# Two channel-mix feed-forward blocks around a Mamba selective-scan layer

A Trainium2 kernel in raw Bass, and a series of changes to it. Each change is traced through the code, then its result is given.

The sequence is cut into chunks of `T` = 128 tokens for two batch rows at a time, and `body(it, pair)` overlaps the scan of chunk `it` with front work on later chunks and back work on earlier ones. The scan takes `NSTEP` = 32 steps, two channel halves of 16 states each. In every step the pool engine writes `h` (a ring of 4 slots) in `products`, the scalar engine writes exponentials into PSUM `decay`, the vector engine scans in place in `h`, the scalar engine copies the last column into `state`, the vector engine multiplies the slot by its row of `bc_all` in `weigh`, and the tensor engine adds it into `y_acc` in `sum_g`. Column 0 of each `decay` segment stays zero, and the carried state is added to column 0 of `h` instead. Semaphores with cumulative counts (`dbx_done`, `decay_done`, `scan_done`, `saved`, `mult_done`, `g_summed`) order the engines.

## The inputs

The reference program's inputs, by name, type and shape:

~~~text
L0_attn_x: float32 [4, 2048, 512]
L0_attn_ln_w: float32 [512]
L0_attn_ln_b: float32 [512]
L0_attn_W_in: float32 [2048, 512]
L0_attn_W_conv: float32 [1024, 4]
L0_attn_b_conv: float32 [1024]
L0_attn_W_xproj: float32 [64, 1024]
L0_attn_W_dt: float32 [1024, 32]
L0_attn_b_dt: float32 [1024]
L0_attn_A_log: float32 [1024, 16]
L0_attn_D_skip: float32 [1024]
L0_attn_W_out: float32 [512, 1024]
L0_ffn_W_r: float32 [512, 512]
L0_ffn_W_k: float32 [512, 512]
L0_ffn_W_v: float32 [512, 512]
L0_ffn_mu_r: float32 [512]
L0_ffn_mu_k: float32 [512]
~~~

## The kernel

This version passes the check below. Parts that the changes do not touch are left out, as marked.

~~~python
from contextlib import ExitStack
import concourse.bass as bass
from concourse import mybir
ALU = mybir.AluOpType
ACT = mybir.ActivationFunctionType
F32 = mybir.dt.float32
I32 = mybir.dt.int32
P = 128
T = 128
SEG = T + 1
EPS = 1e-5
RSQRT_GUESS = 1597463007.0
NEWTON = 3
class Marks:
    def __init__(self, sem, names):
        self.sem, self.names = sem, names.split() if isinstance(names, str) else names
        assert len(set(self.names)) == len(self.names)
    def at(self, chunk, name):
        return chunk * len(self.names) + (self.names.index(name) + 1)
def due(value):
    return not isinstance(value, int) or value > 0
def build(nc, x, mu_r, mu_k, w_r, w_k, w_v, ln_w, ln_b, w_in, w_conv, b_conv, w_x, w_dt, b_dt,
          a_log, d_skip, w_out, out):
    BATCHES, L, D = x.shape
    E, NS = a_log.shape
    R = w_dt.shape[0]
    KC = w_conv.shape[1]
    B = 2
    PAIRS = BATCHES // B
    NCH = L // T * PAIRS
    W = B * T
    CT, ET = D // P, E // P
    HT = ET // 2
    TB = W // P
    NSTEP = 2 * NS
    XR = R + 2 * NS
    NEXP, NSTT = NSTEP * HT, NSTEP * TB
    RING = 4
    SLOTS_BC = 4
    KEEP = 2
    DBANKS = 2
    SAVE = DBANKS // 2
    BANKS = 4
    assert TB == 2 and CT == 4 and HT == 4 and T == P and PAIRS == 2 and R == 32 and NS == 16 and XR == 64
    with ExitStack() as ctx:
        def sb(name, shape, dt=F32):
            return ctx.enter_context(nc.sbuf_tensor(name, shape, dt))
        def ps(name, shape):
            return ctx.enter_context(nc.psum_tensor(name, shape, F32))
        def sem(name):
            return ctx.enter_context(nc.semaphore(name))
        y_acc = ps("y_acc", [P, TB, 512])
        decay = ps("decay", [P, DBANKS, 2, B, T])
        mm = ps("mm", [P, BANKS, 512])
        wr_sb, wk_sb, wv_sb = (sb(n, [P, CT, D]) for n in ("wr_sb", "wk_sb", "wv_sb"))
        win_sb = sb("win_sb", [P, CT, 2 * E])
# ... lines 57 to 84 left out
        delta = sb("delta", [P, 2, HT, W])
        u = sb("u", [P, 2, HT, W])
        bc_all = sb("bc_all", [P, SLOTS_BC, 2, W])
        h = sb("h", [P, RING, HT, B, T])
        carry = sb("carry", [P, 2, NS, HT, B])
        state = sb("state", [P, PAIRS, NSTEP, HT, B])
        y_rows = sb("y_rows", [P, TB, 512])
        bc_dram = nc.dram_tensor("bc_scratch", (NCH, 2 * NS * W), F32).ap()
        v_loaded = sem("v_loaded")
        wk_loaded, wr_loaded, wv_loaded = sem("wk_loaded"), sem("wr_loaded"), sem("wv_loaded")
        win_loaded, wx_loaded = sem("win_loaded"), sem("wx_loaded")
        wdt_loaded, wout_loaded = sem("wdt_loaded"), sem("wout_loaded")
        x_loaded, out_stored = sem("x_loaded"), sem("out_stored")
        bc_stored = sem("bc_stored")
        bc_loaded = [sem(f"bc_loaded{i}") for i in range(SLOTS_BC)]
        init_pool, init_dve, init_act = sem("init_pool"), sem("init_dve"), sem("init_act")
        passed_sp, passed_dve, passed_pool = sem("passed_sp"), sem("passed_dve"), sem("passed_pool")
        decay_done = sem("decay_done")
        dbx_done = sem("dbx_done")
        scan_done = sem("scan_done")
        saved = sem("saved")
        mult_done = sem("mult_done")
        g_summed = sem("g_summed")
        newton = ["guess"] + [f"{q}{i}" for i in range(NEWTON) for q in ("yy", "vyy", "half", "y")]
        f_pe = [Marks(sem(f"ffn{i}_pe"), "T0 T1 k0 k1 r0 r1 v0 v1") for i in range(2)]
        f_act = [Marks(sem(f"ffn{i}_act"), "ln0 ln1 xn0 xn1 lead last pk0 pk1 pk2 pk3 "
                       "pr0 pr1 pr2 pr3 rel0 sq0 rel1 sq1 th0 th1") for i in range(2)]
        f_dve = [Marks(sem(f"ffn{i}_dve"), "st0 st1 mv0 mv1 xk0 xk1 xk2 xk3 xr0 xr1 xr2 xr3 g0 g1"
                       + " o0 o1" * (i == 0)) for i in range(2)]
        f_pool = [Marks(sem(f"ffn{i}_pool"), ["v"] + newton + ["mean", "shift"] + ["o"] * (i == 1))
                  for i in range(2)]
        m_pe = Marks(sem("mamba_pe"), "T0 T1 xs0 xs1 xs2 xs3 xp")
        m_act = Marks(sem("mamba_act"), "xn0 xn1 xn2 xn3 raw0 lead0 last0 tapa0 tapb0 "
                      "raw1 lead1 last1 tapa1 tapb1 th0 th1 raw2 lead2 last2 tapa2 tapb2 "
# ... lines 119 to 135 left out
        GROUPS = [("f0T0", 1, f_act[0], "xn0"), ("f0T1", 1, f_act[0], "xn1"),
# ... lines 137 to 152 left out
        SLOTS = -(-len(GROUPS) // BANKS) * BANKS
        NUMBER = {g[0]: n for n, g in enumerate(GROUPS)}
        def bank(group):
            return mm[:, NUMBER[group] % BANKS, :]
        def bank_free(it, group):
            n = NUMBER[group] - BANKS
            while True:
                if n < 0:
                    n, it = n + SLOTS, it - 1
                if n < len(GROUPS):
                    _, off, marks, name = GROUPS[n]
                    if not isinstance(it, int) or 0 <= it + off < NCH:
                        return marks.sem, marks.at(it + off, name)
                if it < -2:
                    return None
                n -= BANKS
        def soft(hf):
            return u[:, 0, :, :].rearrange("p e w -> p (e w)") if hf == 0 else \
                ffn_row[1][:, :, :].rearrange("p b d -> p (b d)")
        def mix(i, q):
            return ffn_mix[i if q == 1 else 1 - i]
        def col3(t):
            return t.rearrange("p (b t) -> p b t", b=B)
        def fcol(i, ct, lo):
            return ffn_col[i][:, ct, :].rearrange("p (b s) -> p b s", b=B)[:, :, lo:lo + T]
        def run(body, eng):
            for it in (-2, -1, 0, 1):
                body(it, it % PAIRS)
            with eng.Fori(1, NCH // PAIRS - 1) as turn:
                for pair in range(PAIRS):
                    body(turn * PAIRS + pair, pair)
            for it in (NCH - 2, NCH - 1, NCH, NCH + 1):
                body(it, it % PAIRS)
        def has(it, off):
            return not isinstance(it, int) or 0 <= it + off < NCH
        block = ctx.enter_context(nc.Block())
        @block.sync
        def _(sp):
            def rows_of(dram, k, pair, tb):
                return dram[B * pair + tb, bass.ds((k - pair) * (T // PAIRS), T), :]
            def load_x(k, pair):
                if due(count := m_pool.at(k - 1, "res")):
                    sp.wait_ge(m_pool.sem, count)
                    sp.sem_inc(passed_sp, 1)
                if due(count := m_dve.at(k - 1, "ln1")):
                    sp.wait_ge(m_dve.sem, count)
                    sp.sem_inc(passed_sp, 1)
                for tb in range(TB):
                    sp.dma_start(xin[:, tb, :], rows_of(x, k, pair, tb)).then_inc(x_loaded, 16)
            for i, v in ((0, mu_r), (1, mu_k), (4, ln_w), (5, ln_b)):
                sp.dma_start(vec[:, i, :], v).then_inc(v_loaded, 16)
            for i, v in ((0, b_conv), (1, b_dt), (2, d_skip)):
                sp.dma_start(evec[:, i, :], v).then_inc(v_loaded, 16)
            sp.dma_start(conv_sb[:, :, :], w_conv.rearrange("(t p) k -> p t k", p=P)).then_inc(v_loaded, 16)
            sp.dma_start(neg_a[:, :, :], a_log.rearrange("(t p) n -> p t n", p=P)).then_inc(v_loaded, 16)
            load_x(0, 0)
            for dst, src, loaded in ((wk_sb, w_k, wk_loaded), (wr_sb, w_r, wr_loaded),
                                     (wv_sb, w_v, wv_loaded), (win_sb, w_in, win_loaded),
                                     (wx_sb, w_x, wx_loaded)):
                sp.dma_start(dst[:, :, :], src.rearrange("(t p) n -> p t n", p=P)).then_inc(loaded, 16)
            sp.wait_ge(init_pool, 2)
            sp.dma_start(wdt_sb[0:R, :], w_dt).then_inc(wdt_loaded, 16)
            sp.dma_start(wout_sb[:, :, :], w_out.rearrange("(t p) n -> p t n", p=P)).then_inc(wout_loaded, 16)
            def load_bc(k, j):
                if j < SLOTS_BC:
                    if due(count := 16 * (k + 1)):
                        sp.wait_ge(bc_stored, count)
                        sp.sem_inc(passed_sp, 1)
                if due(count := 2 * NSTEP * k + 2 * (j - SLOTS_BC + 1)):
                    sp.wait_ge(dbx_done, count)
                    sp.sem_inc(passed_sp, 1)
                if due(count := NSTEP * k + (j - SLOTS_BC + 1)):
                    sp.wait_ge(mult_done, count)
                    sp.sem_inc(passed_sp, 1)
                row = bc_dram[bass.ds(k, 1), :].rearrange("o (q n w) -> o q n w", q=2, n=NS)[:, :, j % NS, :]
                sp.dma_start(bc_all[:, j % SLOTS_BC, :, :],
                             row.broadcast_to([P, 2, W])).then_inc(bc_loaded[j % SLOTS_BC], 16)
            def body(it, pair):
                if has(it, -2):
                    sp.wait_ge(f_pool[1].sem, f_pool[1].at(it - 2, "o"))
                    sp.sem_inc(passed_sp, 1)
                    for tb in range(TB):
                        sp.dma_start(rows_of(out, it - 2, pair, tb), xout[:, tb, :]).then_inc(out_stored, 16)
                if has(it, 0):
                    for j in range(3, 22):
                        load_bc(it, j)
                if has(it, 2) and has(it, 1):
                    load_x(it + 2, pair)
                if has(it, 0):
                    for j in range(22, NSTEP):
                        load_bc(it, j)
                if has(it, 1):
                    sp.wait_ge(m_act.sem, m_act.at(it + 1, "xp"))
                    sp.sem_inc(passed_sp, 1)
                    sp.dma_start(bc_dram[bass.ds(it + 1, 1), :].rearrange("o (n w) -> (o n) w", n=2 * NS),
                                 xdbl[R:XR, :]).then_inc(bc_stored, 16)
                    load_bc(it + 1, 0)
                    load_bc(it + 1, 1)
                    load_bc(it + 1, 2)
            run(body, sp)
            sp.wait_ge(out_stored, 16 * TB * NCH)
        @block.tensor
        def _(pe):
            pe.wait_ge(init_pool, 3)
            def first(it):
                return isinstance(it, int) and it < 2
# ... lines 259 to 269 left out
            def ffn_turn(it, i, k):
                pe.wait_ge(f_act[i].sem, f_act[i].at(k, "ln1"))
                turn_rows(it, f"f{i}", ffn_row[i], f_pe[i])
            def ffn_r(it, i, k, tb):
                pe.wait_ge(f_dve[i].sem, f_dve[i].at(k, "xr3"))
                if free := bank_free(it, f"f{i}r{tb}"):
                    pe.wait_ge(*free)
                if first(it):
                    pe.wait_ge(wr_loaded, 16)
                for ct in range(CT):
                    last = pe.matmul(bank(f"f{i}r{tb}"), mix(i, 0)[:, ct, tb * P:(tb + 1) * P],
                                     wr_sb[:, ct, :], start=ct == 0, stop=ct == CT - 1)
                last.then_inc(f_pe[i].sem, 1)
# ... lines 283 to 295 left out
            def ffn_v(it, i, k, tb):
                pe.wait_ge(f_act[i].sem, f_act[i].at(k, "sq1"))
                if free := bank_free(it, f"f{i}v{tb}"):
                    pe.wait_ge(*free)
                if first(it):
                    pe.wait_ge(wv_loaded, 16)
                for ct in range(CT):
                    last = pe.matmul(bank(f"f{i}v{tb}"), ffn_col[i][:, ct, tb * P:(tb + 1) * P],
                                     wv_sb[:, ct, :], start=ct == 0, stop=ct == CT - 1)
                last.then_inc(f_pe[i].sem, 1)
            def mamba_turn(it, k):
                pe.wait_ge(m_dve.sem, m_dve.at(k, "in1"))
                turn_rows(it, "m", ffn_row[0], m_pe)
# ... lines 309 to 319 left out
            def xs(it, k, j, pair):
                pe.wait_ge(m_act.sem, m_act.at(k, "xn3"))
                project(it, f"xs{j}", 2 * j * P, m_pe, pair)
            def z(it, j, pair):
                project(it, f"z{j}", E + 2 * j * P, z_pe, pair)
# ... lines 325 to 348 left out
            def sum_skip(k, hf):
                pe.wait_ge(h_act.sem, h_act.at(k, f"dd{hf}"))
                for tb in range(TB):
                    if due(count := y_act.at(k - 1 + hf, f"y{'ab'[tb]}{1 - hf}")):
                        pe.wait_ge(y_act.sem, count)
                    for e in range(HT):
                        last = pe.matmul(y_acc[:, tb, e * P:(e + 1) * P], ffn_mix[1][:, e, tb * P:(tb + 1) * P],
                                         ident[:, :], start=e == 0, stop=False, is_transpose=True,
                                         skip_group_check=True)
                    last.then_inc(h_pe.sem, 1)
# ... lines 359 to 370 left out
            def out_proj(it, k, tb, part):
# ... lines 372 to 374 left out
                        pe.wait_ge(*free)
                if first(it):
                    pe.wait_ge(wout_loaded, 16)
                gated, half = ((u[:, 1, :, :], 1), (ffn_col[1], 0))[part]
                for e in range(HT):
                    last = pe.matmul(bank(f"o{tb}"), gated[:, e, tb * P:(tb + 1) * P],
                                     wout_sb[:, HT * half + e, :], start=part == 0 and e == 0,
                                     stop=part == 1 and e == HT - 1)
                if part == 1 or tb == 1:
                    last.then_inc(y_pe.sem, 1)
            def sum_g(it, s):
                n = s % NS
                if due(count := NSTEP * it + s + 1):
                    pe.wait_ge(mult_done, count)
                for tb in range(TB):
                    for e in range(HT):
                        last = pe.matmul(y_acc[:, tb, e * P:(e + 1) * P], h[:, s % RING, e, tb, :],
                                         ident[:, :], start=False, stop=n == NS - 1, is_transpose=True,
                                         skip_group_check=True)
                last.then_inc(g_summed, 1)
            def body(it, pair):
                scan, front, back = has(it, 0), has(it, 1), has(it, -1)
                f, b = it + 1, it - 1
                for s in range(NSTEP):
                    if s == 0:
                        if back:
                            sum_g(b, NSTEP - 1)
                    elif scan and s % NS not in (1, 2):
                        sum_g(it, s - 1)
                    if front and s == 0:
                        ffn_turn(it, 0, f)
                    if scan and s == 0:
                        z(it, 0, pair)
                    if back and s == 5:
# ... lines 409 to 458 left out
        def _(act):
# ... lines 460 to 522 left out
            def ffn_tanh(i, k, tb):
                act.wait_ge(f_pe[i].sem, f_pe[i].at(k, f"r{tb}"))
                act.activation(ffn_row[i][:, tb, :], bank(f"f{i}r{tb}"), ACT.Tanh,
                               scale=0.5).then_inc(f_act[i].sem, 1)
            def ffn_relu2(i, k, j):
                act.wait_ge(f_pe[i].sem, f_pe[i].at(k, f"k{j}"))
                act.wait_ge(f_dve[i].sem, f_dve[i].at(k, "xr3"))
                o = ffn_col[i][:, 2 * j:2 * j + 2, 0:W]
                act.activation(o, bank(f"f{i}k{j}").rearrange("p (c w) -> p c w", c=2),
                               ACT.Relu).then_inc(f_act[i].sem, 1)
                act.wait_ge(f_act[i].sem, f_act[i].at(k, f"rel{j}"))
                act.activation(o, o, ACT.Square, scale=0.5).then_inc(f_act[i].sem, 1)
            def mamba_columns(k, pair):
                if due(count := z_pe.at(k - 2, "3")):
                    act.wait_ge(z_pe.sem, count)
                for ct in range(CT):
                    if ct % 2 == 0:
                        act.wait_ge(m_pe.sem, m_pe.at(k, f"T{ct // 2}"))
                    act.activation(xn_col[:, pair, ct, :], bank(f"mT{ct // 2}")[:, (ct % 2) * W:(ct % 2 + 1) * W],
                                   ACT.Identity, scale=vec[:, 4, ct:ct + 1],
                                   bias=vec[:, 5, ct:ct + 1]).then_inc(m_act.sem, 1)
# ... lines 544 to 569 left out
            def conv_tanh(k, j):
                act.wait_ge(m_dve.sem, m_dve.at(k, f"c2b{j}"))
                if j >= 2:
                    act.wait_ge(m_dve.sem, m_dve.at(k, f"silu{j - 2}"))
                elif due(count := m_dve.at(k - 1, f"silu{j + 2}")):
                    act.wait_ge(m_dve.sem, count)
                act.activation(ffn_row[0][:, j % 2, :], xc2[:, 2 * j:2 * j + 2, :].rearrange("p c w -> p (c w)"),
                               ACT.Tanh, scale=0.5).then_inc(m_act.sem, 1)
            def x_rows(k):
                act.wait_ge(m_pe.sem, m_pe.at(k, "xp"))
                if due(count := h_pe.at(k - 1, "dt1_1")):
                    act.wait_ge(h_pe.sem, count)
                if due(count := 16 * k):
                    act.wait_ge(bc_stored, count)
                act.activation(xdbl[0:XR, :], bank("xp")[0:XR, 0:W], ACT.Copy,
                               scale=xscale[:, 0:1]).then_inc(m_act.sem, 1)
            def softplus_x(k, hf, j):
                if j == 0:
                    if due(count := NEXP * (k - 1) + NEXP // 2 * (hf + 1)):
                        act.wait_ge(decay_done, count)
                act.wait_ge(h_pe.sem, h_pe.at(k, f"dt{hf}_{j}"))
                for e in (2 * j, 2 * j + 1):
                    act.activation(delta[:, hf, e, :], bank(f"dt{hf}_{j}")[:, (e % 2) * W:(e % 2 + 1) * W],
                                   ACT.Identity,
                                   bias=evec[:, 1, HT * hf + e:HT * hf + e + 1]).then_inc(h_act.sem, 1)
            def softplus_exp(k, hf):
                if hf == 0:
                    if due(count := 2 * NSTEP * (k - 1) + NSTEP):
                        act.wait_ge(dbx_done, count)
                else:
                    if due(count := f_pool[1].at(k - 2, "o")):
# ... lines 601 to 608 left out
            def softplus_ln(k, hf):
                act.wait_ge(h_act.sem, h_act.at(k, f"exp{hf}"))
                act.activation(soft(hf), soft(hf), ACT.Ln, bias=1.0).then_inc(h_act.sem, 1)
# ... lines 612 to 626 left out
            def keep_y(k, hf):
                if due(count := NSTEP * k + NS * (hf + 1)):
                    act.wait_ge(g_summed, count)
                if due(count := y_pe.at(k - 1 + hf, f"T{3 - 2 * hf}")):
                    act.wait_ge(y_pe.sem, count)
                for tb in range(TB):
                    act.activation(y_rows[:, tb, :], y_acc[:, tb, :], ACT.Copy).then_inc(y_act.sem, 1)
            def gate_tanh(k, j):
                act.wait_ge(z_pe.sem, z_pe.at(k, f"{j}"))
                if due(count := y_dve.at(k - 1, f"g{j}")):
                    act.wait_ge(y_dve.sem, count)
                act.activation(gate[:, 2 * j:2 * j + 2, :].rearrange("p c w -> p (c w)"), bank(f"z{j}"),
                               ACT.Tanh, scale=0.5).then_inc(z_act.sem, 1)
            def first_decay(k, hf):
                act.wait_ge(h_pool.sem, h_pool.at(k, f"xa{hf}"))
                c = carry[:, hf, :, :, :].rearrange("p n e b -> p (n e b)")
                act.activation(c, c, ACT.Exp).then_inc(h_act.sem, 1)
            def decays(it, s, j):
                hf, n = divmod(s, NS)
                q = 2 * s + j
                if j == 0:
                    act.wait_ge(h_dve.sem, h_dve.at(it, f"delta{hf}"))
                if due(count := 2 * NSTEP * it + q - DBANKS + 1):
                    act.wait_ge(scan_done, count)
                for e in (2 * j, 2 * j + 1):
                    act.activation(decay[:, q % DBANKS, e % 2, :, 1:T], col3(delta[:, hf, e, :])[:, :, 1:T], ACT.Exp,
                                   scale=neg_a[:, HT * hf + e, n:n + 1]).then_inc(decay_done, 1)
            def save(it, s, pair):
                if due(count := 2 * (NSTEP * it + s + 1)):
                    act.wait_ge(scan_done, count)
                act.activation(state[:, pair, s, :, :], h[:, s % RING, :, :, T - 1], ACT.Copy).then_inc(saved, 1)
            def body(it, pair):
                scan, front, back, ahead = has(it, 0), has(it, 1), has(it, -1), has(it, 2)
                f, b = it + 1, it - 1
                other = (pair + 1) % PAIRS
                for s in range(NSTEP):
                    if scan:
                        decays(it, s, 0)
                        decays(it, s, 1)
                    if s < SAVE:
                        if back:
                            save(b, NSTEP - SAVE + s, other)
                    elif scan:
                        save(it, s - SAVE, pair)
                    if back and s == 2:
                        gate_tanh(b, 3)
                    if back and s == KEEP:
                        keep_y(b, 1)
                    if scan and s == NS + KEEP:
# ... lines 676 to 751 left out
        def _(dve):
            dve.memset(decay[:, :, :, :, :], 0.0).then_inc(init_dve, 1)
            dve.wait_ge(v_loaded, 16 * 9)
            dve.tensor_scalar(vec[:, 2:4, :], vec[:, 0:2, :], -1.0, 1.0, ALU.mult,
                              ALU.add).then_inc(init_dve, 1)
            dve.tensor_scalar(evec[:, 3, :], evec[:, 2, :], 0.5, None, ALU.mult).then_inc(init_dve, 1)
            dve.wait_ge(init_dve, 3)
            def norm_stats(q, marks, k, src):
                for tb in range(TB):
                    dve.bn_stats(stats[q][:, tb, :], src[:, tb, :]).then_inc(marks.sem, 1)
                for tb in range(TB):
                    dve.wait_ge(marks.sem, marks.at(k, f"st{tb}"))
                    dve.sem_inc(passed_dve, 1)
                    dve.bn_aggr(mv[q][:, tb, :], stats[q][:, tb, :]).then_inc(marks.sem, 1)
            def normalise(q, pool_marks, marks, k, src, dst, r0):
                dve.wait_ge(pool_marks.sem, pool_marks.at(k, f"y{NEWTON - 1}"))
                for tb in range(TB):
                    dve.tensor_scalar(dst[:, tb, :], src[:, tb, :], mv[q][:, tb, 0:1],
                                      rs[q][:, r0 + tb:r0 + tb + 1], ALU.subtract,
                                      ALU.mult).then_inc(marks.sem, 1)
            def ffn_stats(i, k, src):
                if due(count := f_pool[i].at(k - 1, "mean")):
                    dve.wait_ge(f_pool[i].sem, count)
                norm_stats(i, f_dve[i], k, src)
            def ffn_mix_in(i, k, q):
                for ct in range(CT):
                    dve.wait_ge(f_act[i].sem, f_act[i].at(k, f"{'pr' if q == 0 else 'pk'}{ct}"))
                    m = col3(mix(i, q)[:, ct, :])
                    dve.scalar_tensor_tensor(out=m, in0=fcol(i, ct, 1), scalar=vec[:, q, ct:ct + 1],
                                             in1=m, op0=ALU.mult, op1=ALU.add).then_inc(f_dve[i].sem, 1)
            def ffn_gate(i, k, tb):
                dve.wait_ge(f_pe[i].sem, f_pe[i].at(k, f"v{tb}"))
                dve.wait_ge(f_act[i].sem, f_act[i].at(k, f"th{tb}"))
                g = ffn_row[i][:, tb, :]
                dve.scalar_tensor_tensor(out=g, in0=g, scalar=1.0, in1=bank(f"f{i}v{tb}"), op0=ALU.add,
                                         op1=ALU.mult).then_inc(f_dve[i].sem, 1)
            def ffn_add(k, tb):
                dve.wait_ge(f_dve[0].sem, f_dve[0].at(k, f"g{tb}"))
                dve.tensor_tensor(xin[:, tb, :], ffn_row[0][:, tb, :], xin[:, tb, :],
                                  ALU.add).then_inc(f_dve[0].sem, 1)
            def mamba_inner(k):
                normalise(2, m_pool, m_dve, k, xin, ffn_row[0], TB)
            def mamba_outer(k, pair):
                if due(count := y_dve.at(k - 2, "x1")):
                    dve.wait_ge(y_dve.sem, count)
                normalise(2, m_pool, m_dve, k, xin, res[:, pair, :, :], 0)
            def conv_taps(k, j):
                for q in range(KC - 1):
                    for c in range(2):
                        et = 2 * j + c
                        if q == 0:
                            dve.wait_ge(m_act.sem, m_act.at(k, f"tap{'ab'[c]}{j}"))
                        else:
                            dve.wait_ge(m_dve.sem, m_dve.at(k, f"c{q - 1}{'ab'[c]}{j}"))
                        o = col3(xc2[:, et, :])
                        dve.scalar_tensor_tensor(out=o, in0=xs_pad[:, j % 2, c, :, q:q + T],
                                                 scalar=conv_sb[:, et, q:q + 1], in1=o, op0=ALU.mult,
                                                 op1=ALU.add).then_inc(m_dve.sem, 1)
            def conv_silu(k, j):
                dve.wait_ge(m_act.sem, m_act.at(k, f"th{j}"))
                o = xc2[:, 2 * j:2 * j + 2, :].rearrange("p c w -> p (c w)")
                dve.scalar_tensor_tensor(out=o, in0=ffn_row[0][:, j % 2, :], scalar=1.0, in1=o, op0=ALU.add,
                                         op1=ALU.mult).then_inc(m_dve.sem, 1)
            def softplus_sum(k, hf):
                dve.wait_ge(h_act.sem, h_act.at(k, f"ln{hf}"))
                d = delta[:, hf, :, :].rearrange("p e w -> p (e w)")
                dve.scalar_tensor_tensor(out=d, in0=d, scalar=0.0,
                                         in1=soft(hf), op0=ALU.max,
                                         op1=ALU.add).then_inc(h_dve.sem, 1)
            def gate_silu(k, j):
                dve.wait_ge(z_act.sem, z_act.at(k, f"{j}"))
                g = gate[:, 2 * j:2 * j + 2, :].rearrange("p c w -> p (c w)")
                dve.scalar_tensor_tensor(out=g, in0=g, scalar=1.0, in1=bank(f"z{j}"), op0=ALU.add,
                                         op1=ALU.mult).then_inc(z_dve.sem, 1)
            def gate_y(k, j):
                dve.wait_ge(y_pe.sem, y_pe.at(k, f"T{j}"))
                dve.wait_ge(z_dve.sem, z_dve.at(k, f"{j}"))
                if j < 2:
                    if due(count := f_pe[1].at(k - 1, "v1")):
                        dve.wait_ge(f_pe[1].sem, count)
                    o = ffn_col[1][:, 2 * j:2 * j + 2, 0:W]
                else:
                    if due(count := 2 * NSTEP * (k + 1)):
                        dve.wait_ge(dbx_done, count)
                    o = u[:, 1, 2 * j - HT:2 * j - HT + 2, :]
                dve.tensor_tensor(o, gate[:, 2 * j:2 * j + 2, :],
                                  bank(f"YT{j}").rearrange("p (c w) -> p c w", c=2),
                                  ALU.mult).then_inc(y_dve.sem, 1)
            def out_add(k, tb, pair):
                dve.wait_ge(y_pe.sem, y_pe.at(k, f"o{tb}"))
                dve.wait_ge(m_pool.sem, m_pool.at(k, "res"))
                if due(count := 16 * TB * k):
                    dve.wait_ge(out_stored, count)
                dve.scalar_tensor_tensor(out=xout[:, tb, :], in0=bank(f"o{tb}"), scalar=0.5,
                                         in1=res[:, pair, tb, :], op0=ALU.mult,
                                         op1=ALU.add).then_inc(y_dve.sem, 1)
            def scan(it, s, j):
                q = 2 * s + j
                if j == 0:
                    if due(count := 2 * NSTEP * it + 2 * s + 2):
                        dve.wait_ge(dbx_done, count)
                if due(count := NEXP * it + 2 * (q + 1)):
                    dve.wait_ge(decay_done, count)
                hs = h[:, s % RING, 2 * j:2 * j + 2, :, :].rearrange("p e b t -> p (e b t)")
                dve.tensor_tensor_scan(hs, decay[:, q % DBANKS, :, :, :].rearrange("p e b t -> p (e b t)"),
                                       hs, 0.0, ALU.mult, ALU.add).then_inc(scan_done, 1)
            def weigh(it, s):
                if due(count := 2 * (NSTEP * it + s + 1)):
                    dve.wait_ge(scan_done, count)
                if due(count := NSTEP * it + s + 1):
                    dve.wait_ge(saved, count)
                dve.wait_ge(bc_loaded[s % SLOTS_BC], it * (16 * NSTEP // SLOTS_BC) + 16 * (s // SLOTS_BC + 1))
                hs = h[:, s % RING, :, :, :]
                cc = bc_all[:, s % SLOTS_BC, 1, :].rearrange("p (b t) -> p b t", b=B)
                dve.tensor_tensor(hs, hs, cc.unsqueeze(1).broadcast_to([P, HT, B, T]),
                                  ALU.mult).then_inc(mult_done, 1)
            def body(it, pair):
                scn, front, back, ahead = has(it, 0), has(it, 1), has(it, -1), has(it, 2)
                f, b = it + 1, it - 1
                other = (pair + 1) % PAIRS
                for s in range(NSTEP):
                    if scn:
                        scan(it, s, 0)
                        scan(it, s, 1)
                    if s == 0:
                        if back:
                            weigh(b, NSTEP - 1)
                    elif scn:
                        weigh(it, s - 1)
                    if back and s == 0:
                        gate_y(b, 0)
                        gate_y(b, 1)
                    if back and s == 1:
                        gate_silu(b, 3)
                    if front:
                        if s == 2:
                            ffn_mix_in(0, f, 1)
                        if s == 3:
                            ffn_mix_in(0, f, 0)
                    if scn and s == 3:
                        gate_silu(it, 0)
                    if scn and s == 15:
                        gate_silu(it, 1)
                    if back and s == 7:
                        gate_y(b, 2)
                        gate_y(b, 3)
                    if front:
                        if s == 9:
                            ffn_gate(0, f, 0)
                        if s == 10:
                            ffn_gate(0, f, 1)
                            ffn_add(f, 0)
                            ffn_add(f, 1)
                            dve.wait_ge(f_dve[0].sem, f_dve[0].at(f, "o1"))
                            if due(count := m_pool.at(f - 1, "v2")):
                                dve.wait_ge(m_pool.sem, count)
                            norm_stats(2, m_dve, f, xin)
                    if back and s == 11:
                        out_add(b, 0, other)
                    if scn and s == 11:
                        softplus_sum(it, 1)
                    if front and s == 12:
# ... lines 914 to 946 left out
        def _(pool):
# ... lines 948 to 952 left out
            pool.memset(xdbl[:, :], 0.0).then_inc(init_pool, 1)
            pool.memset(state[:, :, :, :, :], 0.0).then_inc(init_pool, 1)
            pool.memset(xs_last[:, :, :, :, :], 0.0).then_inc(init_pool, 1)
            for i in range(2):
# ... lines 957 to 965 left out
            def rsqrt(q, marks, k, n):
# ... lines 967 to 969 left out
                pool.tensor_scalar(y.bitcast(I32), v.bitcast(I32), -0.5, RSQRT_GUESS, ALU.mult,
                                   ALU.add).then_inc(marks.sem, 1)
                before = "guess"
                for i in range(NEWTON):
                    pool.wait_ge(marks.sem, marks.at(k, before))
                    pool.tensor_tensor(t, y, y, ALU.mult).then_inc(marks.sem, 1)
                    pool.wait_ge(marks.sem, marks.at(k, f"yy{i}"))
                    pool.tensor_tensor(t, t, v, ALU.mult).then_inc(marks.sem, 1)
                    pool.wait_ge(marks.sem, marks.at(k, f"vyy{i}"))
                    pool.sem_inc(passed_pool, 1)
                    pool.tensor_scalar(t, t, -0.5, 1.5, ALU.mult, ALU.add).then_inc(marks.sem, 1)
                    pool.wait_ge(marks.sem, marks.at(k, f"half{i}"))
                    pool.tensor_tensor(y, y, t, ALU.mult).then_inc(marks.sem, 1)
                    before = f"y{i}"
            def ffn_rstd(i, k):
# ... lines 985 to 988 left out
                pool.tensor_scalar(nv[i][:, 0:TB], mv[i][:, :, 1], 1.0, EPS, ALU.mult,
                                   ALU.add).then_inc(f_pool[i].sem, 1)
                rsqrt(i, f_pool[i], k, TB)
                pool.wait_ge(f_pool[i].sem, f_pool[i].at(k, f"y{NEWTON - 1}"))
                pool.tensor_tensor(shift[i][:, :], mv[i][:, :, 0], rs[i][:, 0:TB],
                                   ALU.mult).then_inc(f_pool[i].sem, 1)
                pool.wait_ge(f_pool[i].sem, f_pool[i].at(k, "mean"))
                pool.sem_inc(passed_pool, 1)
                pool.tensor_scalar(shift[i][:, :], shift[i][:, :], -1.0, 0.0, ALU.mult,
                                   ALU.add).then_inc(f_pool[i].sem, 1)
            def ffn_add(k):
                pool.wait_ge(f_dve[1].sem, f_dve[1].at(k, "g1"))
                pool.tensor_tensor(xout[:, :, :], xout[:, :, :], ffn_row[1][:, :, :],
                                   ALU.add).then_inc(f_pool[1].sem, 1)
            def mamba_rstd(k):
                if due(count := m_dve.at(k - 1, "ln1")):
                    pool.wait_ge(m_dve.sem, count)
                pool.wait_ge(m_dve.sem, m_dve.at(k, "mv1"))
                pool.sem_inc(passed_pool, 1)
                pool.tensor_scalar(nv[2][:, 0:TB], mv[2][:, :, 1], 1.0, EPS, ALU.mult,
                                   ALU.add).then_inc(m_pool.sem, 1)
                pool.tensor_scalar(nv[2][:, TB:2 * TB], mv[2][:, :, 1], 1.0 + EPS, EPS * EPS, ALU.mult,
                                   ALU.add).then_inc(m_pool.sem, 1)
                rsqrt(2, m_pool, k, 2 * TB)
            def make_res(k, pair):
                pool.wait_ge(m_dve.sem, m_dve.at(k, "ln1"))
                pool.tensor_tensor(res[:, pair, :, :], res[:, pair, :, :], xin[:, :, :], ALU.add).then_inc(m_pool.sem, 1)
            def first_delta(k, hf):
                pool.wait_ge(h_dve.sem, h_dve.at(k, f"delta{hf}"))
                d0 = delta[:, hf, :, :].rearrange("p e (b t) -> p e b t", b=B)[:, :, :, 0]
                pool.tensor_tensor(carry[:, hf, :, :, :],
                                   neg_a[:, HT * hf:HT * (hf + 1), :].rearrange("p e n -> p n e")
                                   .unsqueeze(3).broadcast_to([P, NS, HT, B]),
                                   d0.unsqueeze(1).broadcast_to([P, NS, HT, B]),
                                   ALU.mult).then_inc(h_pool.sem, 1)
            def first_state(k, hf, pair):
                pool.wait_ge(h_act.sem, h_act.at(k, f"a0{hf}"))
                if due(count := NSTEP * (k - 2) + NS * (hf + 1)):
                    pool.wait_ge(saved, count)
                pool.tensor_tensor(carry[:, hf, :, :, :], carry[:, hf, :, :, :],
                                   state[:, pair, NS * hf:NS * (hf + 1), :, :],
                                   ALU.mult).then_inc(h_pool.sem, 1)
            def make_u(k, hf):
                pool.wait_ge(m_dve.sem, m_dve.at(k, "silu3"))
                if hf == 1:
                    if due(count := y_pe.at(k - 1, "half1")):
                        pool.wait_ge(y_pe.sem, count)
                pool.tensor_tensor(u[:, hf, :, :], delta[:, hf, :, :], xc2[:, HT * hf:HT * (hf + 1), :],
                                   ALU.mult).then_inc(h_pool.sem, 1)
            def products(it, s, pair):
                hf, n = divmod(s, NS)
                if due(count := NSTEP * it + s - RING + 1):
                    pool.wait_ge(g_summed, count)
                    pool.sem_inc(passed_pool, 1)
                pool.wait_ge(bc_loaded[s % SLOTS_BC], it * (16 * NSTEP // SLOTS_BC) + 16 * (s // SLOTS_BC + 1))
                if n == 0:
                    pool.wait_ge(h_pool.sem, h_pool.at(it, f"carry{hf}"))
                bb = bc_all[:, s % SLOTS_BC, 0, :].rearrange("p (b t) -> p b t", b=B)
                pool.tensor_tensor(h[:, s % RING, :, :, :],
                                   u[:, hf, :, :].rearrange("p e (b t) -> p e b t", b=B),
                                   bb.unsqueeze(1).broadcast_to([P, HT, B, T]),
                                   ALU.mult).then_inc(dbx_done, 1)
                pool.wait_ge(dbx_done, 2 * NSTEP * it + 2 * s + 1)
                first = h[:, s % RING, :, :, 0]
                pool.tensor_tensor(first, first, carry[:, hf, n, :, :], ALU.add).then_inc(dbx_done, 1)
            def body(it, pair):
                scn, front, back, ahead = has(it, 0), has(it, 1), has(it, -1), has(it, 2)
                f, b = it + 1, it - 1
                for s in range(NSTEP):
                    if scn:
                        products(it, s, pair)
                    if has(it, -2) and s == 2:
                        ffn_add(it - 2)
                    if front and s == 12:
                        mamba_rstd(f)
                    if scn and s == 12:
                        first_delta(it, 1)
                    if scn and s == 15:
                        make_u(it, 1)
                        first_state(it, 1, pair)
                    if back and s == 17:
                        ffn_rstd(1, b)
                    if front and s == 18:
                        make_res(f, (pair + 1) % PAIRS)
                    if ahead and s == 27:
                        ffn_rstd(0, it + 2)
                    if front and s == 29:
                        first_delta(f, 0)
                    if front and s == 31:
                        make_u(f, 0)
                        first_state(f, 0, 1 - pair)
            run(body, pool)
def kernel(L0_attn_x, L0_attn_ln_w, L0_attn_ln_b, L0_attn_W_in, L0_attn_W_conv, L0_attn_b_conv,
# ... lines 1082 to 1086 left out
    def by_tile(v):
        return np.asarray(v).reshape(-1, P).T
# ... lines 1089 to 1099 left out
    args = [nc.dram_tensor(n, a.shape, mybir.dt.from_np(a.dtype), kind="ExternalInput").ap()
            for n, a in arrays.items()]
    out = nc.dram_tensor("out_0", tuple(L0_attn_x.shape), F32, kind="ExternalOutput").ap()
# ... lines 1103 to 1106 left out
~~~

## The check

Each version is built for the chip and then run in the instruction-level simulator with its race detector on. The run must end, and the outputs must be finite and agree with the reference within bounds. A version can fail by a data race (a PSUM bank conflict among them), a semaphore race, a deadlock, NaN or inf, wrong values, a read of memory that it has not written, or a refusal by the build. The simulator fills memory that was never written with NaN and refuses most reads of bytes that still belong to an earlier tile.

## Change 1, to the kernel above

This one passes the check and is taken as given; a later change starts from it.

~~~diff
--- before.py
+++ after.py
@@ -103,7 +103,7 @@
         dbx_done = sem("dbx_done")
         scan_done = sem("scan_done")
         saved = sem("saved")
-        mult_done = sem("mult_done")
+        mult_done, pool_mult_done = sem("mult_done"), sem("pool_mult_done")
         g_summed = sem("g_summed")
         newton = ["guess"] + [f"{q}{i}" for i in range(NEWTON) for q in ("yy", "vyy", "half", "y")]
         f_pe = [Marks(sem(f"ffn{i}_pe"), "T0 T1 k0 k1 r0 r1 v0 v1") for i in range(2)]
@@ -1051,6 +1051,17 @@
                 pool.wait_ge(dbx_done, 2 * NSTEP * it + 2 * s + 1)
                 first = h[:, s % RING, :, :, 0]
                 pool.tensor_tensor(first, first, carry[:, hf, n, :, :], ALU.add).then_inc(dbx_done, 1)
+            def weigh(it, s):
+                if due(count := 2 * (NSTEP * it + s + 1)):
+                    pool.wait_ge(scan_done, count)
+                    pool.sem_inc(passed_pool, 1)
+                if due(count := NSTEP * it + s + 1):
+                    pool.wait_ge(saved, count)
+                    pool.sem_inc(passed_pool, 1)
+                hs = h[:, s % RING, :, :, :]
+                cc = bc_all[:, s % SLOTS_BC, 1, :].rearrange("p (b t) -> p b t", b=B)
+                pool.tensor_tensor(hs, hs, cc.unsqueeze(1).broadcast_to([P, HT, B, T]),
+                                   ALU.mult).then_inc(pool_mult_done, 1)
             def body(it, pair):
                 scn, front, back, ahead = has(it, 0), has(it, 1), has(it, -1), has(it, 2)
                 f, b = it + 1, it - 1
~~~

## Change 2, on top of change 1

~~~diff
--- before.py
+++ after.py
@@ -166,6 +166,14 @@
                 if it < -2:
                     return None
                 n -= BANKS
+        def pools(s):
+            return s % 4 == 3
+        def weighed(it, s):
+            if s < 0:
+                s, it = s + NSTEP, it - 1
+            if pools(s):
+                return pool_mult_done, NSTEP // 4 * it + s // 4 + 1
+            return mult_done, NSTEP * 3 // 4 * it + s - s // 4 + 1
         def soft(hf):
             return u[:, 0, :, :].rearrange("p e w -> p (e w)") if hf == 0 else \
                 ffn_row[1][:, :, :].rearrange("p b d -> p (b d)")
@@ -221,8 +229,9 @@
                 if due(count := 2 * NSTEP * k + 2 * (j - SLOTS_BC + 1)):
                     sp.wait_ge(dbx_done, count)
                     sp.sem_inc(passed_sp, 1)
-                if due(count := NSTEP * k + (j - SLOTS_BC + 1)):
-                    sp.wait_ge(mult_done, count)
+                done, count = weighed(k, j - SLOTS_BC)
+                if due(count):
+                    sp.wait_ge(done, count)
                     sp.sem_inc(passed_sp, 1)
                 row = bc_dram[bass.ds(k, 1), :].rearrange("o (q n w) -> o q n w", q=2, n=NS)[:, :, j % NS, :]
                 sp.dma_start(bc_all[:, j % SLOTS_BC, :, :],
@@ -384,8 +393,9 @@
                     last.then_inc(y_pe.sem, 1)
             def sum_g(it, s):
                 n = s % NS
-                if due(count := NSTEP * it + s + 1):
-                    pe.wait_ge(mult_done, count)
+                done, count = weighed(it, s)
+                if due(count):
+                    pe.wait_ge(done, count)
                 for tb in range(TB):
                     for e in range(HT):
                         last = pe.matmul(y_acc[:, tb, e * P:(e + 1) * P], h[:, s % RING, e, tb, :],
@@ -873,10 +883,7 @@
                     if scn:
                         scan(it, s, 0)
                         scan(it, s, 1)
-                    if s == 0:
-                        if back:
-                            weigh(b, NSTEP - 1)
-                    elif scn:
+                    if scn and s > 0 and not pools(s - 1):
                         weigh(it, s - 1)
                     if back and s == 0:
                         gate_y(b, 0)
@@ -1068,6 +1075,11 @@
                 for s in range(NSTEP):
                     if scn:
                         products(it, s, pair)
+                    if s == 1:
+                        if back:
+                            weigh(b, NSTEP - 1)
+                    elif scn and s > 1 and pools(s - 2):
+                        weigh(it, s - 2)
                     if has(it, -2) and s == 2:
                         ffn_add(it - 2)
                     if front and s == 12:
~~~

The change gives every fourth step's `weigh` to the pool engine, which counts it in `pool_mult_done`, and makes `load_bc` and `sum_g` take semaphore and count from `weighed`. Two things are to be checked: whether the counts from `weighed` match each engine's increments at every step and across iterations, and whether `weigh` placed after a later `products` on the pool queue leaves no circular wait through `g_summed`.

The vector engine weighs each step not of the form 4m + 3, 24 an iteration; the pool engine weighs 3, 7, ..., 27 at s = 5, 9, ..., 29 and step 31 at s = 1 of the next iteration, 8 in all. `weighed` returns 24 * it + s - s // 4 + 1 (step 4 gives 4, step 12 gives 10) and 8 * it + s // 4 + 1, the ordinal of that call. For negative `s` it moves to step s + 32 of it - 1, and at `it = NCH` `back` still issues the last `weigh`. `sum_g` waits for its own step, and `load_bc` for step j - 4, the last one to use that row of `bc_all`. The pool's `weigh` needs no new row wait: `products` of that step already waited for `bc_loaded` on that queue.

`weigh(it, 7)` follows `products(it, 9)`, which waits for `g_summed` at 32 * it + 6, ended by `sum_g(it, 5)`; the tensor engine issues that before `sum_g(it, 7)`. The pool queue first waits for `sum_g(it, 7)` in `products(it, 11)`, behind the `weigh`. `weigh(b, 31)` follows `products(it, 1)`, needing `sum_g(b, 29)`, and precedes `products(it, 3)`, needing `sum_g(b, 31)`. Its `scan_done` and `saved` waits rest on earlier pool products, so no circle closes.

Verdict: it passes the check.

Result: the version passed the check.

## Change 3, to the kernel above

~~~diff
--- before.py
+++ after.py
@@ -853,8 +853,9 @@
                 if due(count := NEXP * it + 2 * (q + 1)):
                     dve.wait_ge(decay_done, count)
                 hs = h[:, s % RING, 2 * j:2 * j + 2, :, :].rearrange("p e b t -> p (e b t)")
-                dve.tensor_tensor_scan(hs, decay[:, q % DBANKS, :, :, :].rearrange("p e b t -> p (e b t)"),
-                                       hs, 0.0, ALU.mult, ALU.add).then_inc(scan_done, 1)
+                dd = decay[:, q % DBANKS, :, :, :].rearrange("p e b t -> p (e b t)")
+                dve.tensor_tensor_scan(dd, dd,
+                                       hs, state[:, 0, s, 0, 0:1], ALU.mult, ALU.add).then_inc(scan_done, 1)
             def weigh(it, s):
                 if due(count := 2 * (NSTEP * it + s + 1)):
                     dve.wait_ge(scan_done, count)
@@ -863,7 +864,7 @@
                 dve.wait_ge(bc_loaded[s % SLOTS_BC], it * (16 * NSTEP // SLOTS_BC) + 16 * (s // SLOTS_BC + 1))
                 hs = h[:, s % RING, :, :, :]
                 cc = bc_all[:, s % SLOTS_BC, 1, :].rearrange("p (b t) -> p b t", b=B)
-                dve.tensor_tensor(hs, hs, cc.unsqueeze(1).broadcast_to([P, HT, B, T]),
+                dve.tensor_tensor(hs, decay[:, 0:2, :, :, :].rearrange('p q e b t -> p (q e) b t'), cc.unsqueeze(1).broadcast_to([P, HT, B, T]),
                                   ALU.mult).then_inc(mult_done, 1)
             def body(it, pair):
                 scn, front, back, ahead = has(it, 0), has(it, 1), has(it, -1), has(it, 2)
~~~

The change makes `scan` write its result over `decay`, with an initial value taken from `state`, and makes `weigh` read `decay` and write its product to `h`. Two things are to be checked: whether `decay` still holds step `s`'s scan results when `weigh(it, s)` reads it, and whether `save` finds the step's final states in `h`.

At s = 1 the vector engine issues `scan(0, 1, 0)`, `scan(0, 1, 1)` and then `weigh(0, 0)`. With `DBANKS` = 2 steps 0 and 1 share banks 0 and 1. `scan(0, 1, 0)` waits for `decay_done` at 6, so `decays(0, 1, 0)` has already rewritten columns 1:T of bank 0, and the scan then stores step 1's result there. `weigh(0, 0)` reads both banks but waits for `scan_done` at 2, the scans of step 0; those of step 1 are increments 3 and 4. The VectorE page of the Trainium skill says the DRAIN after an op does not make a same-engine read after write safe, and no wait covers increment 3, so this read of `decay` races with `scan(0, 1, 0)`. Even with that scan completed, the banks no longer hold step 0.

`save(0, 0, pair)` copies column T - 1 of `h`, which `scan` no longer writes. `weigh` waits for `saved`, so the copy takes the unscanned product from `products`. That is a second fault, but the read is ordered, so it gives wrong values and no race; the unordered read in `weigh(0, 0)` is caught when it is issued, before any output is compared.

Verdict: it fails with a data race.

Result: the version failed with a data race.

~~~text
RaceCondition: Single-core race (core 0)
READ(decay) without proper synchronization with prior op WRITE(decay) which is DVE instruction #63, but this READ is only synchronized with DVE instructions through #62.
Prior Instruction I-9608 : DVE TensorScalarPtr wait:S[decay_done]>=6 out=[dt.float32@decay_set:[[1024, 128], [1, 512]]] in=[dt.float32@decay_set:[[1024, 128], [1, 512]], dt.float32@state_set+8:[[512, 128], [1, 1]], dt.float32@h_set+1024:[[4096, 128], [1, 512]]] op0=AluOpType.mult reverse0=False op1=AluOpType.add reverse1=False apply_transpose=False is_tensor_scalar_addr=False is_scalar_tensor_tensor=True is_tensor_tensor_scan=True negate_second_output=False  update:S[scan_done]++1
[cut]
~~~

## Change 4, on top of change 2

~~~diff
--- before.py
+++ after.py
@@ -393,9 +393,8 @@
                     last.then_inc(y_pe.sem, 1)
             def sum_g(it, s):
                 n = s % NS
-                done, count = weighed(it, s)
-                if due(count):
-                    pe.wait_ge(done, count)
+                if due(count := NSTEP * it + s + 1):
+                    pe.wait_ge(mult_done, count)
                 for tb in range(TB):
                     for e in range(HT):
                         last = pe.matmul(y_acc[:, tb, e * P:(e + 1) * P], h[:, s % RING, e, tb, :],
~~~

The change makes `sum_g` wait on `mult_done` for `NSTEP * it + s + 1` instead of the semaphore and count that `weighed` returns. Two things are to be checked: whether `mult_done` reaches that count at every step with the calls of `weigh` left to the vector engine, and whether `sum_g` reads a slot of `h` weighed by the pool engine only after that multiplication has finished.

The vector engine weighs only steps not of the form 4m + 3, so `mult_done` gains 24 an iteration while `sum_g` asks for 32 * it + s + 1. The tenth vector step is 12, so `sum_g(0, 9)`, which asks for 10, needs `weigh(0, 12)`. That call stands at s = 13 behind `scan(0, 13, 0)`, which needs `products(0, 13)`, which waits for `g_summed` at 10, the increment of `sum_g(0, 9)` itself. A circle would close there, at step 9.

Step 3 comes earlier on the tensor queue. `sum_g(0, 3)` waits for `mult_done` at 4, and the fourth increment is the vector engine's `weigh(0, 4)` at s = 5, behind the scans of step 5. Those reach back to `products(0, 5)` on the pool engine. The pool's `weigh(0, 3)`, which writes slot 3, is issued after `products(0, 5)` and counts only in `pool_mult_done`. So the count of 4 can be reached while that multiplication is still writing, and the matmuls of `sum_g(0, 3)` read slot 3 unordered against it. This race is met before the circle.

Verdict: it fails with a data race.

Result: the version failed with a data race.

~~~text
RaceCondition: Single-core race (core 0)
READ(h) without proper synchronization with prior op WRITE(h) which is Pool instruction #80, but this READ is only synchronized with Pool instructions through #79.
Prior Instruction I-13254 :  PL TensorTensor out=[dt.float32@h_set+3072:[[4096, 128], [1, 1024]]] in=[dt.float32@h_set+3072:[[4096, 128], [1, 1024]], dt.float32@bc_all_set+1792:[[2048, 128], [0, 4], [1, 256]]] op=AluOpType.mult  update:S[pool_mult_done]++1
Current Instruction I-1849 :  PE Matmult wait:S[mult_done]>=4 out=[dt.float32@y_acc_set:[[1024, 128], [1, 128]]] in=[dt.float32@ident_set:[[128, 128], [1, 128]], dt.float32@h_set+3072:[[4096, 128], [1, 128]]] start_tensor_calc=False stop_tensor_calc=False is_transpose=True tile_size=(128, 128) tile_position=(0, 0) 
~~~
